# A change to a kernel

A Trainium2 kernel in Tile. Each change is traced through the code before it is run; then its result is given, and at the end why.

## The inputs

From the reference program:

~~~python
kernel_name = 'mk_sandwich_d1_jaxref_r4_343e3b'
_drawn_inputs = setup_inputs
def setup_inputs(seed: int=0):
    np.random.seed(seed)
    _w = jnp.asarray
    def _L0_attn_setup():
        import jax, jax.numpy as jnp
        import numpy as np
        H = 16
        G = 4
        THETA = 10000.0
        def _rope(x, cos, sin):
            x0 = x[..., ::2]
            x1 = x[..., 1::2]
            r0 = x0 * cos - x1 * sin
            r1 = x0 * sin + x1 * cos
            return jnp.stack([r0, r1], axis=-1).reshape(x.shape)
        key = jax.random.key(seed)
        ks = jax.random.split(key, 5)
        B, S, D = (2, 512, 256)
        return {'x': jax.random.normal(ks[0], (B, S, D), jnp.float32), 'Wq': jax.random.normal(ks[1], (D, D), jnp.float32) * 0.02, 'Wk': jax.random.normal(ks[2], (D, D // G), jnp.float32) * 0.02, 'Wv': jax.random.normal(ks[3], (D, D // G), jnp.float32) * 0.02, 'Wo': jax.random.normal(ks[4], (D, D), jnp.float32) * 0.02}
    _L0_attn_in = _L0_attn_setup()
    def _L0_ffn_setup():
        import jax, jax.numpy as jnp
        import numpy as np
        THRESH_FACTOR = 0.7
        def ternary_quantize(w):
            delta = THRESH_FACTOR * jnp.mean(jnp.abs(w))
            return jnp.where(w > delta, 1.0, jnp.where(w < -delta, -1.0, 0.0)).astype(w.dtype)
        key = jax.random.key(seed)
        k1, k2, k3 = jax.random.split(key, 3)
        B, S, D_IN, D_OUT = (8, 1024, 256, 256)
        inp = {'input': jax.random.normal(k1, (B, S, D_IN), dtype=jnp.float32), 'weight': jax.random.normal(k2, (D_OUT, D_IN), dtype=jnp.float32) * (1.0 / np.sqrt(D_IN)), 'alpha': jnp.ones((1,), dtype=jnp.float32), 'bias': jax.random.normal(k3, (D_OUT,), dtype=jnp.float32) * (1.0 / np.sqrt(D_IN))}
        return inp
    _L0_ffn_in = _L0_ffn_setup()
    _d = {'L0_attn_x': _L0_attn_in['x'], 'L0_attn_Wq': _L0_attn_in['Wq'], 'L0_attn_Wk': _L0_attn_in['Wk'], 'L0_attn_Wv': _L0_attn_in['Wv'], 'L0_attn_Wo': _L0_attn_in['Wo'], 'L0_ffn_weight': _L0_ffn_in['weight'], 'L0_ffn_alpha': _L0_ffn_in['alpha'], 'L0_ffn_bias': _L0_ffn_in['bias']}
    _x0 = _d['L0_attn_x']
    _d['L0_attn_x'] = jax.random.normal(jax.random.fold_in(jax.random.key(seed), 1), (8, 1024, 256), dtype=_x0.dtype)
    del _x0
    return _d
def setup_inputs(seed=0):
    import zlib
    import numpy as np
    out = dict(_drawn_inputs(seed))
    spreads = {}
    factors = {'L0_attn_Wq': 3.738, 'L0_attn_Wk': 3.697, 'L0_ffn_bias': 8.0}
    for name, (base, spread) in spreads.items():
        noise = np.random.default_rng([zlib.crc32(name.encode()), seed]).standard_normal(out[name].shape)
        drawn = base * np.exp(spread * noise) if base else spread * noise
        out[name] = jnp.asarray(drawn.astype(out[name].dtype))
    for name, factor in factors.items():
        out[name] = (out[name] * factor).astype(out[name].dtype)
    return out
~~~

## The kernel

This version passes the check below. Parts that the changes do not touch are left out, as marked.

~~~python
from contextlib import ExitStack
import concourse.bass as bass
import concourse.tile as tile
from concourse import mybir
from concourse.masks import make_identity
from concourse._compat import with_exitstack
F32 = mybir.dt.float32
F32R = mybir.dt.float32r
AF = mybir.ActivationFunctionType
ALU = mybir.AluOpType
AX = mybir.AxisListType
PSUM = bass.MemoryType.PSUM
DRAM = bass.MemoryType.DRAM
P = 128
H = 16
HKV = 4
G = H // HKV
HD = 16
UT = 4
UQ = UT * P
# ... lines 21 to 23 left out
def kernel_body(
    ctx: ExitStack,
    tc: tile.TileContext,
    x: bass.AP,
    w_q: bass.AP,
    w_k: bass.AP,
    w_v: bass.AP,
    w_o: bass.AP,
# ... lines 32 to 39 stand in the diff
    B, S, D = x.shape
    DK = HKV * HD
    ROT = D + DK
    QKV = ROT + DK
    ND = D // P
    NK = S // P
    UPB = S // UQ
    NU = B * UPB
    NROW = 3 * HD
# ... lines 49 to 51 left out
    const = ctx.enter_context(tc.tile_pool(name="const", bufs=1))
    xp = ctx.enter_context(tc.tile_pool(name="xp", bufs=2))
    small = ctx.enter_context(tc.tile_pool(name="small", bufs=4))
    work = ctx.enter_context(tc.tile_pool(name="work", bufs=2))
    qkp = ctx.enter_context(tc.tile_pool(name="qkp", bufs=1))
    ep = ctx.enter_context(tc.tile_pool(name="ep", bufs=4))
    avp = ctx.enter_context(tc.tile_pool(name="avp", bufs=5))
    tailp = ctx.enter_context(tc.tile_pool(name="tailp", bufs=1))
    dram = ctx.enter_context(tc.tile_pool(name="dram", bufs=3, space=DRAM))
    ps_mx = ctx.enter_context(tc.tile_pool(name="ps_mx", bufs=2, space=PSUM))
    ps_e = ctx.enter_context(tc.tile_pool(name="ps_e", bufs=3, space=PSUM))
    ps_av = ctx.enter_context(tc.tile_pool(name="ps_av", bufs=1, space=PSUM))
    def load_x(u, tag, bufs):
        b, half = divmod(u, UPB)
        t = xp.tile([P, UT, D], F32, tag=tag, name=f"{tag}_{u}", bufs=bufs)
        src = x[b, half * UQ : (half + 1) * UQ, :].rearrange("(t p) d -> p t d", p=P)
        for ts in (slice(0, 2), slice(2, 4)) if u == 0 else (slice(0, 4),):
# ... lines 69 to 71 left out
    ident = const.tile([P, P], F32, name="ident")
# ... lines 73 to 75 left out
    fill = const.tile([32, 2, P], F32, name="fill")
    for i, value in enumerate((0.0, -1.0)):
        nc.gpsimd.memset(fill[:, i, :], value)
    ident_r = const.tile([P, P], F32R, name="ident_r")
    nc.scalar.copy(ident_r, ident)
    wqkv = tailp.tile([P, ND, QKV], F32, tag="hl0", name="wqkv")
    for src, lo, n in ((w_q, 0, D), (w_k, D, DK), (w_v, ROT, DK)):
# ... lines 83 to 95 stand in the diff
    bias_bc = const.tile([P, D], F32, name="bias_bc")
    nc.sync.dma_start(out=bias_bc, in_=bias.partition_broadcast(P))
    alpha_bc = const.tile([P, 1], F32, name="alpha_bc")
    nc.sync.dma_start(out=alpha_bc, in_=alpha.partition_broadcast(P))
    k_st, v_aug, q_st = [], [], []
    for i in range(2):
        q_st.append(const.tile([P, G, 2, UQ], F32R, name=f"q_st{i}"))
    for i in range(3):
        k_st.append(const.tile([P, 2, S], F32R, name=f"k_st{i}"))
        v_aug.append(const.tile([P, NK, HKV, 32], F32, name=f"v_aug{i}"))
    def fill_rows(st, value, lo, n):
        width = st.shape[1] * st.shape[2] * (st.shape[3] if len(st.shape) > 3 else 1)
        for a in range(2):
            dst = st[64 * a + lo : 64 * a + lo + n].bitcast(F32)
            nc.sync.dma_start(
                out=dst.rearrange("p j c t -> p (j c t)" if len(st.shape) > 3 else "p c t -> p (c t)"),
                in_=fill_d[value : value + 1, 0:width].to_broadcast([n, width]),
            )
    def fill_constant_parts(i):
# ... lines 115 to 122 stand in the diff
        else:
            nc.scalar.copy(hi, src)
    def split_lo(eng, lo, src, hi):
        eng.tensor_tensor(lo, src, hi.bitcast(F32), ALU.subtract)
# ... lines 127 to 138 stand in the diff
            spare[0] += 1
            if spare[0] % 5 < 2:
                return ps_mx.tile(shape, dtype, tag="sm", name=name)
        return ps_e.tile(shape, dtype, tag="se", name=name)
    wt = const.tile([P, ND, D], F32R, name="wt")
    ffn = {}
    def measure():
        ffn["ones"] = work.tile([P, P], F32, tag="qt", name="ones")
        nc.gpsimd.memset(ffn["ones"], 1.0)
        ffn["w"] = tailp.tile([P, ND, D], F32, tag="a0", name="fw")
        nc.sync.dma_start(out=ffn["w"], in_=ffn_w.rearrange("(c p) d -> p c d", p=P))
    def add_up():
        part = ffn["part"] = small.tile([P, 1], F32, tag="part", name="part")
# ... lines 152 to 167 left out
        pt = psum([P, ND, D], "pt_w")
# ... lines 169 to 182 left out
        sc = small.tile([P, 2, 2], F32, tag="lnsc", name="lnsc")[:, :, :n]
# ... lines 184 to 187 left out
    def ln_apply(eng, dst, src, stats):
        mv, sc = stats
        for t in range(src.shape[1]):
# ... lines 191 to 194 left out
            eng.tensor_scalar(
                dst[:, t, :],
                src[:, t, :],
                sc[:, 0, t : t + 1] if eng is nc.gpsimd else mv[:, t, 0:1],
                sc[:, 1, t : t + 1],
                ALU.add if eng is nc.gpsimd else ALU.subtract,
# ... lines 201 to 226 stand in the diff
                self.xn = [xn[:, 2 * p : 2 * p + 2, :] for p in range(2)]
                self.xs = [xs[:, :, 2 * p : 2 * p + 2, :] for p in range(2)]
            else:
                self.xn = [
                    tailp.tile([P, 2, D], F32, tag=f"xn{p}", name=f"xn_{u}_{p}") for p in range(2)
                ]
                self.xs = [
                    ep.tile([P, 2, 2, D], F32R, tag="e", name=f"xs_{u}_{p}") for p in range(2)
                ]
        def stats(self, p):
            self.sc[p] = ln_stats(x_sb[self.u][:, 2 * p : 2 * p + 2, :])
        def norm(self, p, eng=None):
            src = x_sb[self.u][:, 2 * p : 2 * p + 2, :]
            ln_apply(eng or self.eng, self.xn[p], src, self.sc[p])
        def hi(self, p, eng=None):
            split_hi(eng or self.eng, self.xs[p][:, 0], self.xn[p])
        def lo(self, p):
            split_lo(self.eng, self.xs[p][:, 1], self.xn[p], self.xs[p][:, 0])
        def begin(self, p):
            self.stats(p)
            self.norm(p)
            self.hi(p)
# ... lines 249 to 337 stand in the diff
            for a in range(2):
                for band, l in enumerate((0, 0, 1)):
                    row = 64 * a + HD * band
                    nc.sync.dma_start(
# ... lines 342 to 366 stand in the diff
        nc.vector.tensor_scalar(shift, shift, -1.0, None, ALU.mult)
        return sel, selk, shift
# ... lines 369 to 385 stand in the diff
        def q(self, j, p):
# ... lines 387 to 399 stand in the diff
    def stack_queries(u):
        for a in range(2):
            for band, l in enumerate((0, 1, 0)):
# ... lines 403 to 412 stand in the diff
        if u < NU - 1:
            return q_st[u % 2][:, j, r2, :]
        return q_st[u % 2][:, :, r2, j * P : (j + 1) * P]
    def max_half(k, r2):
        i, m = divmod(k, NK)
        u = i // G
        ch, t = divmod(m, UT)
        queries = block_queries(i, r2)
        queries = queries[:, t * P : (t + 1) * P] if u < NU - 1 else queries[:, t]
# ... lines 422 to 424 left out
        sc = ps_mx.tile([P, 2, 512], F32, tag="sm", name=f"sm_{i}_{m}_{r2}")
# ... lines 426 to 441 left out
        hl = mhl[i] = small.tile([P, 2, 2, 2 * UT], F32R, tag="mhl", name=f"mhl_{i}")
        order = "(r t)" if i // G < NU - 1 else "(t r)"
        hi, lo = (hl[:, :, l].rearrange(f"p a {order} -> p t a r", r=2) for l in range(2))
        nc.vector.tensor_copy(hi, mc)
        nc.vector.tensor_tensor(lo, mc, hi.bitcast(F32), ALU.subtract)
    def shift_rows(i):
        hl = mhl.pop(i)
        pm = psum([8 * UT, P], f"pm_{i}", F32R)
        nc.tensor.transpose(pm, hl.rearrange("p a l x -> p (a l x)"), ident_r)
        mh = work.tile([8 * UT, P], F32, tag="mh", name=f"mh_{i}")
        nc.scalar.copy(mh, pm.bitcast(F32))
        n = 4 * UT
        for a in range(2):
            row = 64 * a + NROW
            dst = block_queries(i)[row : row + 2].bitcast(F32)
# ... lines 457 to 463 stand in the diff
        queries = block_queries(i, r2)
        e = es[n, r2] = ep.tile([P, 2, 512], F32, tag="e", name=f"e_{i}_{kt}_{r2}")
        late = n + LEAD >= NSTEP
        if late:
            sc2 = ps_mx.tile([P, 2, 512], F32, tag="sm", name=f"se_{i}_{kt}_{r2}")
        for a in range(2):
            rows = slice(64 * a, 64 * a + 64)
            if late:
                sc = sc2[:, a, :]
            else:
                sc = ps_e.tile([P, 512], F32, tag="se", name=f"se_{i}_{kt}_{r2}_{a}")
# ... lines 475 to 486 left out
    def av_step(n):
# ... lines 488 to 493 left out
        for r in (1, 2, 3, 0):
            nc.tensor.matmul(
# ... lines 496 to 499 left out
                stop=(kt == NK - 1),
            )
        if kt == NK - 1:
            a = av_sb[u, j] = avp.tile([P, UQ], F32, tag="avsb", name=f"avsb_{i}")
            if n < NSTEP - 1:
                nc.scalar.copy(a, av_ps[0])
            else:
# ... lines 507 to 512 stand in the diff
            self.u = u
            self.xr = load_x(u, "xr", 1)
            self.a, self.on, self.hl, self.xt, self.x1, self.sc = {}, {}, {}, {}, {}, {}
        def new(self, what, p):
            shape, dtype = ([P, 2, 2, D], F32R) if what == "hl" else ([P, 2, D], F32)
            return tailp.tile(shape, dtype, tag=f"{what}{p}", name=f"{what}_{self.u}_{p}")
        def eng(self, p):
# ... lines 520 to 555 stand in the diff
                split_hi(nc.gpsimd, hl[:, 0], self.on[p])
# ... lines 557 to 569 stand in the diff
            x1 = self.x1[p] = self.new("x1", p)
            ln_apply(self.eng(p), x1, self.a[p], self.sc[p])
            self.eng(p).tensor_tensor(x1, x1, self.xr[:, self.tiles(p), :], ALU.add)
        def norm(self, p):
            self.on[p] = self.new("xn", p)
            ln_apply(self.eng(p), self.on[p], self.x1[p], self.sc[p])
        def stats_a(self, p):
            self.sc[p] = ln_stats(self.a[p])
            self.add(p)
        def stats_x(self, p):
            self.sc[p] = ln_stats(self.x1[p])
            self.norm(p)
            self.split(p)
        def stats_f(self, p):
            self.sc[p] = ln_stats(self.a[p])
            self.end(p)
        def ffn(self, p):
# ... lines 587 to 595 stand in the diff
                nc.scalar.activation(f, pf, AF.Identity, scale=alpha_bc)
                eng.tensor_tensor(f, f, bias, ALU.add)
            else:
                eng.scalar_tensor_tensor(f, pf, alpha_bc, bias, ALU.mult, ALU.add)
        def end(self, p):
            u, f = self.u, self.a[p]
            ln_apply(self.eng(p), f, f, self.sc[p])
            self.eng(p).tensor_tensor(f, self.x1[p], f, ALU.add)
            b, half = divmod(u, UPB)
            tiles = out[b, half * UQ : (half + 1) * UQ, :].rearrange("(t p) d -> p t d", p=P)
            nc.sync.dma_start(out=tiles[:, self.tiles(p), :], in_=f)
    class LastTail(Tail):
        width = 1
        def __init__(self, u):
            super().__init__(u)
            self.xn = qkp.tile([P, UT, D], F32, tag="xn", name="xn_last", bufs=2)
        def new(self, what, p):
            i = (B - 3) % 3 if what == "x1" else (B - 2) % 3
            if what == "xn":
                return self.xn[:, p : p + 1]
            if what == "hl":
                tile = k_st[i][:, p // 2, (p % 2) * 2 * D : (p % 2 + 1) * 2 * D]
                return tile.rearrange("p (l t d) -> p l t d", l=2, t=1)
            return v_aug[i][:, 2 * p : 2 * p + 2].rearrange("p t r d -> p (t r d)").unsqueeze(1)
        def eng(self, p):
# ... lines 621 to 632 stand in the diff
        sf = sa
        def sx(self, p):
            self.sc[p] = ln_stats(self.x1[p])
        def warm(self, n):
            for _ in range(n):
                nc.tensor.matmul(self.junk, ident_r, k_st[1][:, 0, :UQ], start=True, stop=True)
    todo = {}
    def at(step, f, *args):
        assert step >= -START
        todo.setdefault(step, []).append((f, args))
    projects, tails = {}, {}
    def begin_project(u):
        projects[u] = Project(u, nc.gpsimd)
    def begin_tail(u):
        tails[u] = Tail(u) if u < NU - 1 else LastTail(u)
    def part(of, u, name, *args):
        getattr(of[u], name)(*args)
# ... lines 650 to 665 stand in the diff
        (21, "n", 1), (22, "x", 0), (23, "o", 1), (23, "ffn", 0), (24, "attn", 1),
        (25, "stats_a", 1), (25, "stats_f", 0), (26, "n", 2), (27, "stats_x", 1), (28, "o", 2),
        (29, "attn", 2), (29, "x", 1), (30, "stats_a", 2), (30, "ffn", 1), (31, "stats_f", 1),
# ... lines 669 to 684 stand in the diff
        return lambda: getattr(projects[0], name)(*args)
    def second(name, *args):
        return lambda: getattr(projects[1], name)(*args)
# ... lines 688 to 719 stand in the diff
    for u in range(3, NU):
        start = SPU * (u - 3)
# ... lines 722 to 730 stand in the diff
    for u in range(2, NU):
        at(SPU * (u - 1) + 1, stack_queries, u)
    for u in range(NU - 1):
        start = SPU * (u + 1)
        at(start + 1, begin_tail, u)
        for k, *p in T_PARTS:
            at(start + k, part, tails, u, *p)
# ... lines 738 to 743 left out
        first, end = halves_by(n - 1), halves_by(n)
# ... lines 745 to 769 left out
    due, picks = [], []
    with tc.manual_schedule(engines={E.PE, E.DVE, E.Activation, E.Pool}):
        sels = row_pickers()
        warm.append(ps_av.tile([P, UQ], F32, tag="av", name="warm"))
        keep_warm(11)
        p0 = projects[0] = Project(0, nc.vector)
# ... lines 776 to 789 stand in the diff
        load(2)
# ... lines 791 to 820 stand in the diff
            step(n)
    with tc.manual_schedule(engines={E.PE, E.DVE}):
        for n in range(2, NSTEP + 1):
            step(n)
        assert not todo and not due
    spare[0] = 1
    with tc.manual_schedule(engines={E.PE, E.DVE, E.Activation, E.Pool}):
        last = tails[NU - 1]
        last.junk = ps_av.tile([P, UQ], F32, tag="av", name="junk")
        for name, p in (
# ... lines 831 to 833 left out
            ("stats_f", 3),
        ):
            getattr(last, name)(p)
def _tables(S, D, DK):
    import numpy as np
    inv = np.float32(1.0) / np.float32(10000.0) ** (
# ... lines 840 to 852 stand in the diff
    "L0_attn_Wk",
    "L0_attn_Wv",
    "L0_attn_Wo",
    "L0_ffn_weight",
    "L0_ffn_alpha",
    "L0_ffn_bias",
]
def kernel(**inputs):
    import numpy as np
    import concourse.bacc as bacc
    from concourse.bass_utils import run_bass_kernel_spmd
# ... lines 864 to 871 stand in the diff
        args.append(
            nc.dram_tensor(
                f"in_{name}", a.shape, mybir.dt.from_np(a.dtype), kind="ExternalInput"
            ).ap()
        )
    args.append(nc.dram_tensor("out_x", shape, F32, kind="ExternalOutput").ap())
# ... lines 878 to 881 left out
~~~

## The check

Each version is built for the chip and then run in the instruction-level simulator with its race detector on. The run must end, and the outputs must be finite and agree with the reference within bounds. A version can fail by a data race, a semaphore race, a deadlock, NaN or inf, wrong values, a read of memory that it has not written, or a refusal by the build. The simulator fills memory that was never written with NaN and refuses most reads of bytes that still belong to an earlier tile. Tile gives a tile its slot at its first write; tiles of one tag take their slots in the order in which the code first writes them, while other ready work may be reordered; a deadlock over slots is found when the kernel is built.

## Change 1, to the kernel above

~~~diff
--- before.py
+++ after.py
@@ -32,8 +32,10 @@
     ffn_w: bass.AP,
     alpha: bass.AP,
     bias: bass.AP,
-    cos: bass.AP,
-    sin: bass.AP,
+    cos_q: bass.AP,
+    sin_q: bass.AP,
+    cos_k: bass.AP,
+    sin_k: bass.AP,
     out: bass.AP,
 ):
     nc = tc.nc
@@ -83,13 +85,16 @@
         nc.sync.dma_start(
             out=wqkv[:, :, lo : lo + n], in_=src.rearrange("(c p) n -> p c n", p=P)
         )
-    cos_sb = const.tile([P, NK, ROT // 2], F32, name="cos_sb")
-    sin_sb = const.tile([P, NK, ROT], F32, name="sin_sb")
+    cos_q_sb, sin_q_sb = (const.tile([P, S], F32, name=f"{n}_q_sb") for n in ("cos", "sin"))
+    cos_k_sb = const.tile([P, NK, DK // 2], F32, name="cos_k_sb")
+    sin_k_sb = const.tile([P, NK, DK], F32, name="sin_k_sb")
+    nc.sync.dma_start(out=cos_k_sb, in_=cos_k)
+    nc.sync.dma_start(out=sin_k_sb, in_=sin_k)
     fill_d = dram.tile([2, 32 * P], F32, tag="fill", name="fill_d", bufs=1)
     for half in range(UPB):
-        ts = slice(half * UT, (half + 1) * UT)
-        nc.sync.dma_start(out=cos_sb[:, ts, :], in_=cos[:, ts, :])
-        nc.sync.dma_start(out=sin_sb[:, ts, :], in_=sin[:, ts, :])
+        tok = slice(half * UQ, (half + 1) * UQ)
+        nc.sync.dma_start(out=cos_q_sb[:, tok], in_=cos_q[:, tok])
+        nc.sync.dma_start(out=sin_q_sb[:, tok], in_=sin_q[:, tok])
         if half == 0:
             nc.sync.dma_start(out=fill_d.rearrange("i (p c) -> p i c", p=32), in_=fill)
             x_sb[1] = load_x(1, "x", 2)
@@ -115,8 +120,6 @@
         if i > 0:
             fill_rows(k_st[i], 1, NROW, 64 - NROW)
         nc.gpsimd.memset(v_aug[i], 1.0)
-        if i == 1:
-            fill_rows(q_st[i], 0, NROW, 64 - NROW)
     def split_hi(eng, hi, src):
         if eng is nc.gpsimd:
             eng.tensor_scalar(hi, src, 1.0, 0.0, ALU.mult, ALU.add)
@@ -127,12 +130,12 @@
     def split(eng, hi, lo, src):
         split_hi(eng, hi, src)
         split_lo(eng, lo, src, hi)
-    def split_weights(w, name, eng=None):
-        parts = [const.tile(list(w.shape), F32R, name=name + l) for l in "hl"]
-        split_hi(eng, parts[0], w)
-        yield parts
-        split_lo(nc.gpsimd, parts[1], w, parts[0])
-        yield
+    def parts_of(w, name):
+        return [const.tile(list(w.shape), F32R, name=name + l) for l in "hl"]
+    def by_pairs(w):
+        return w[:, :, :D].rearrange("p c (m e) -> p c e m", e=2)
+    def by_place(w):
+        return w[:, :, :D].rearrange("p c (e m) -> p c e m", e=2)
     spare = [1]
     def psum(shape, name, dtype=F32):
         if spare[0]:
@@ -201,26 +204,33 @@
                 ALU.mult,
             )
     def transposed(src, tag, name, copy=nc.scalar.copy):
-        pt = psum([P, 2, ND, P], f"pt_{name}", F32R)
+        pt = psum([P, ND, 2 * P], f"pt_{name}", F32R)
         for t in range(2):
             for c in range(ND):
-                nc.tensor.transpose(pt[:, t, c, :], src[:, t, c * P : (c + 1) * P], ident_r)
-        dst = work.tile([P, 2, ND, P], F32R, tag=tag, name=name)
+                nc.tensor.transpose(
+                    pt[:, c, t * P : (t + 1) * P], src[:, t, c * P : (c + 1) * P], ident_r
+                )
+        dst = work.tile([P, ND, 2 * P], F32R, tag=tag, name=name)
         copy(dst, pt.bitcast(F32))
         return dst
     TERMS = ((0, 0), (0, 1), (1, 0))
-    def product(out, xt, t, w, terms=TERMS):
+    def chunk(part, c):
+        return part[c] if isinstance(part, list) else part[:, c]
+    def product(out, left, right, terms=TERMS):
         steps = [(i, j, c) for i, j in terms for c in range(ND)]
         for k, (i, j, c) in enumerate(steps):
             nc.tensor.matmul(
-                out, xt[i][:, t, c, :], w[j][:, c, :], start=(k == 0), stop=(k == len(steps) - 1)
-            )
+                out, chunk(left[i], c), chunk(right[j], c), start=(k == 0), stop=(k == len(steps) - 1)
+            )
+    def columns(parts, lo, n=P):
+        return [part[:, :, lo : lo + n] for part in parts]
     dq = {}
     class Project:
         def __init__(self, u, eng):
             self.u, self.eng = u, eng
             self.b, self.half = divmod(u, UPB)
-            self.xt, self.sc, self.rot, self.hl = {}, {}, None, {}
+            self.xt, self.sc, self.hl = {}, {}, {}
+            self.q_rot = self.k_rot = None
             if u not in (1, 2):
                 xn = qkp.tile([P, UT, D], F32, tag="xn", name=f"xn_{u}", bufs=2)
                 xs = qkp.tile([P, 2, UT, D], F32R, tag="hl", name=f"xs_{u}")
@@ -249,89 +259,91 @@
             self.lo(p)
         def x(self, p, l):
             self.xt[p, l] = transposed(self.xs[p][:, l], f"xt{l}", f"xt{l}_{self.u}_{p}")
-        def product(self, t):
-            u, ts = self.u, self.half * UT + t
-            if self.rot is None:
-                self.rot = qkp.tile([P, UT, ROT], F32, tag="xn", name=f"rot_{u}", bufs=2)
-            pq = psum([P, QKV], f"pq_{u}_{t}")
-            product(pq, [self.xt[t // 2, l] for l in range(2)], t % 2, wqkv_s)
-            nc.scalar.copy(self.rot[:, t, :], pq[:, :ROT])
+        def kv(self, p):
+            u, ts = self.u, slice(self.half * UT + 2 * p, self.half * UT + 2 * p + 2)
+            if self.k_rot is None:
+                self.k_rot = qkp.tile([P, UT, DK], F32, tag="k_rot", name=f"k_rot_{u}")
+            pkv = psum([P, 2, 2, DK], f"pkv_{u}_{p}")
+            xt = [self.xt[p, l] for l in range(2)]
+            for t in range(2):
+                product(pkv[:, t], columns(xt, t * P), columns(wqkv_s, D, 2 * DK))
+            nc.scalar.copy(self.k_rot[:, 2 * p : 2 * p + 2, :], pkv[:, :, 0, :])
             nc.scalar.copy(
                 v_aug[self.b % 3][:, ts, :, 0:HD],
-                pq[:, ROT:].rearrange("p (r d) -> p r d", d=HD),
-            )
-        def rotate(self, t, n=1, lo=0, hi=ROT, eng=None):
-            eng, ts = eng or self.eng, slice(self.half * UT + t, self.half * UT + t + n)
-            rot = self.rot[:, t : t + n, lo:hi]
-            t2 = work.tile([P, n, hi - lo], F32, tag="t2", name=f"t2_{self.u}_{t}_{lo}", bufs=3)
+                pkv[:, :, 1, :].rearrange("p t (r d) -> p t r d", d=HD),
+            )
+        def rotate_k(self, eng=None):
+            eng, ts = eng or self.eng, slice(self.half * UT, (self.half + 1) * UT)
+            rot = self.k_rot
+            t2 = work.tile([P, UT, DK], F32, tag="t2k", name=f"t2k_{self.u}", bufs=1)
             for e in range(2):
                 eng.tensor_tensor(
-                    t2[:, :, e::2], rot[:, :, 1 - e :: 2], sin_sb[:, ts, lo + e : hi : 2], ALU.mult
+                    t2[:, :, e::2], rot[:, :, 1 - e :: 2], sin_k_sb[:, ts, e::2], ALU.mult
                 )
             pairs = rot.rearrange("p t (i e) -> p t i e", e=2)
-            eng.tensor_tensor(
-                pairs,
-                pairs,
-                cos_sb[:, ts, lo // 2 : hi // 2]
-                .unsqueeze(3)
-                .to_broadcast([P, n, (hi - lo) // 2, 2]),
-                ALU.mult,
-            )
+            cos = cos_k_sb[:, ts].unsqueeze(3).to_broadcast([P, UT, DK // 2, 2])
+            eng.tensor_tensor(pairs, pairs, cos, ALU.mult)
             eng.tensor_tensor(rot, rot, t2, ALU.add)
-        def p(self, t):
-            self.product(t)
-            self.rotate(t)
-        def parts(self, what):
-            if what not in self.hl:
-                if what == "q":
-                    t = qkp.tile([P, 2, ND, UQ], F32R, tag="hl", name=f"hlq_{self.u}")
-                elif self.u == 1:
-                    t = ep.tile([DK, 2, UQ], F32R, tag="e", name=f"hlk_{self.u}")
-                else:
-                    t = qkp.tile([DK, 2, UQ], F32R, tag="hlk", name=f"hlk_{self.u}")
-                self.hl[what] = t
-            return self.hl[what]
-        def split(self, dst, pt, name, eng):
-            if eng is not nc.vector:
-                qt = work.tile([P, UQ], F32, tag="qt", name=name)[: pt.shape[0]]
-                if len(pt.shape) == 3:
-                    qt = qt.rearrange("p (c k) -> p c k", c=ND)
-                nc.scalar.copy(qt, pt)
-                pt = qt
-            split(eng, dst[:, 0], dst[:, 1], pt)
+        def split_k(self, eng=None):
+            eng = eng or self.eng
+            self.k_parts = qkp.tile([P, UT, 2, DK], F32R, tag="k_parts", name=f"ks_{self.u}")
+            split(eng, self.k_parts[:, :, 0], self.k_parts[:, :, 1], self.k_rot)
+        def k(self):
+            pt = psum([P, UQ], f"ptk_{self.u}", F32R)
+            for t in range(UT):
+                nc.tensor.transpose(
+                    pt[:, t * P : (t + 1) * P],
+                    self.k_parts[:, t].rearrange("p l d -> p (l d)"),
+                    ident_r,
+                )
+            self.hl["k"] = qkp.tile([P, UQ], F32R, tag="hlk", name=f"hlk_{self.u}", bufs=2)
+            nc.scalar.copy(self.hl["k"], pt.bitcast(F32))
+        def q_product(self, p):
+            if self.q_rot is None:
+                self.q_rot = qkp.tile([P, 2, UQ], F32, tag="xn", name=f"q_rot_{self.u}", bufs=2)
+            pq = psum([P, 2, 2 * P], f"pq_{self.u}_{p}")
+            for e in range(2):
+                product(pq[:, e], columns(wqkv_s, e * P), [self.xt[p, l] for l in range(2)])
+            nc.scalar.copy(self.q_rot[:, :, self.tokens(p)], pq)
+        def tokens(self, p):
+            return slice(2 * p * P, 2 * (p + 1) * P)
+        def rotate_q(self, p, eng=None):
+            eng = eng or self.eng
+            ts = slice(self.half * UQ + 2 * p * P, self.half * UQ + 2 * (p + 1) * P)
+            rot = self.q_rot[:, :, self.tokens(p)]
+            t2 = work.tile([P, 2, 2 * P], F32, tag="t2", name=f"t2_{self.u}_{p}")
+            for dst, table in ((t2, sin_q_sb), (rot, cos_q_sb)):
+                factor = table[:, ts].unsqueeze(1).to_broadcast([P, 2, 2 * P])
+                eng.tensor_tensor(dst, rot, factor, ALU.mult)
+            eng.tensor_tensor(rot[:, 0], rot[:, 0], t2[:, 1], ALU.subtract)
+            eng.tensor_tensor(rot[:, 1], rot[:, 1], t2[:, 0], ALU.add)
+        def split_q(self, p, eng=None):
+            if "q" not in self.hl:
+                self.hl["q"] = qkp.tile([P, 2, 2, UQ], F32R, tag="hl", name=f"hlq_{self.u}")
+            hi, lo = (self.hl["q"][:, l, :, self.tokens(p)] for l in range(2))
+            split(eng or self.eng, hi, lo, self.q_rot[:, :, self.tokens(p)])
         def q(self, p):
-            u = self.u
-            pt = psum([P, ND, 2 * P], f"ptq_{u}_{p}")
-            for c in range(ND):
-                for t in range(2):
-                    nc.tensor.transpose(
-                        pt[:, c, t * P : (t + 1) * P],
-                        self.rot[:, 2 * p + t, c * P : (c + 1) * P],
-                        ident,
-                    )
-            tok = slice(2 * p * P, 2 * (p + 1) * P)
-            self.split(self.parts("q")[:, :, :, tok], pt, f"qt_{u}_{p}", self.eng)
-        def k(self, eng=None):
-            u = self.u
-            pt = psum([DK, UQ], f"ptk_{u}")
-            for t in range(UT):
-                nc.tensor.transpose(pt[:, t * P : (t + 1) * P], self.rot[:, t, D:ROT], ident)
-            self.split(self.parts("k"), pt, f"kt_{u}", eng or self.eng)
+            self.q_product(p)
+            self.rotate_q(p)
+            self.split_q(p)
         def q_to_dram(self):
-            dq[self.u] = dram.tile([2, P, ND, UQ], F32, tag="dq", name=f"dq_{self.u}")
+            dq[self.u] = dram.tile([2, D, UQ], F32, tag="dq", name=f"dq_{self.u}")
             nc.sync.dma_start(
-                out=dq[self.u].rearrange("l p c t -> p l c t"),
-                in_=self.parts("q").bitcast(F32),
+                out=dq[self.u].rearrange("l (m e) t -> m l e t", e=2),
+                in_=self.hl["q"].bitcast(F32),
             )
         def k_and_dram(self):
             self.k()
             self.k_over_dram()
             self.q_to_dram()
+        def rotate_split_k(self):
+            self.rotate_k()
+            self.split_k()
         def k_over_dram(self):
             u = self.u
             dk = dram.tile([2, DK, UQ], F32, tag="dk", name=f"dk_{u}")
             nc.sync.dma_start(
-                out=dk.rearrange("l p t -> p l t"), in_=self.parts("k").bitcast(F32)
+                out=dk.rearrange("l p t -> (l p) t"), in_=self.hl["k"].bitcast(F32)
             )
             keys = slice(self.half * UQ, (self.half + 1) * UQ)
             src = dk.rearrange("l (r a d) t -> a l d r t", a=2, d=HD)
@@ -342,25 +354,22 @@
                         out=k_st[self.b % 3][row : row + HD, :, keys].bitcast(F32), in_=src[a, l]
                     )
     def row_pickers():
-        sel = tailp.tile([P, 2, G, P], F32R, tag="hl1", name="sel")
-        nc.vector.memset(sel.bitcast(F32), 0.0)
-        rows = sel.rearrange("p l j (a b d) -> p l j a b d", a=2, d=HD)
-        eye = ident.rearrange("p (a j d) -> p j a d", a=2, d=HD)
-        for j in range(G):
-            nc.vector.tensor_copy(
-                rows[:, 0, j, :, 0:3:2, :],
-                eye[:, j].unsqueeze(2).to_broadcast([P, 2, 2, HD]),
-            )
-            nc.vector.tensor_copy(rows[:, 1, j, :, 1, :], eye[:, j])
-        selk = tailp.tile([DK, 2, 2, P], F32R, tag="a0", name="selk")
-        nc.vector.memset(selk.bitcast(F32), 0.0)
-        rows = selk.rearrange("p l r (a b d) -> p l r a b d", a=2, d=HD)
-        eye = ident[:DK, :DK].rearrange("p (r a d) -> p r a d", a=2, d=HD)
-        for r in range(2):
-            nc.vector.tensor_copy(
-                rows[:, 0, r, :, 0:2, :], eye[:, r].unsqueeze(2).to_broadcast([DK, 2, 2, HD])
-            )
-            nc.vector.tensor_copy(rows[:, 1, r, :, 2, :], eye[:, r])
+        room = q_st[1].rearrange("p j c t -> p (j c t)")
+        n = 4 * G * P
+        sel = room[:, :n].rearrange("p (l e j x) -> p l e j x", l=2, e=2, j=G)
+        selk = room[:, n : n + 2 * P].rearrange("p (r x) -> p r x", r=2)
+        nc.vector.memset(room[:, : n + 2 * P].bitcast(F32), 0.0)
+        half = small.tile([P, P // 2], F32, tag="half", name="half", bufs=1)
+        nc.vector.tensor_tensor(half, ident[:, : P // 2], ident[:, P // 2 :], ALU.add)
+        eye = half.rearrange("p (a j d) -> p j a d", a=2, j=G)
+        for e in range(2):
+            for band, l in enumerate((0, 1, 0)):
+                rows = sel[:, l, e].rearrange("p j (a b d e) -> p j a b d e", a=2, e=2, d=HD // 2)
+                nc.vector.tensor_copy(rows[:, :, :, band, :, e], eye)
+        eye = ident.rearrange("p (l r a d) -> p l r a d", l=2, r=2, a=2)
+        for band, l in enumerate((0, 0, 1)):
+            rows = selk.rearrange("p r (a b d) -> p r a b d", a=2, d=HD)
+            nc.vector.tensor_copy(rows[:, :, :, band, :], eye[:, l])
         shift = const.tile([P, 1], F32, name="shift")
         rows = ident.rearrange("p (a d) -> p a d", a=2)[:, :, NROW:]
         nc.vector.tensor_reduce(shift, rows, AX.XY, ALU.add)
@@ -369,17 +378,9 @@
     class PickRows:
         def __init__(self, sels):
             self.sel, self.selk, self.shift = sels
-        def picked(self, weights, parts, name):
-            ps = psum([P, UQ], name)
-            for l in range(2):
-                nc.tensor.matmul(ps, weights[l], parts[l], start=(l == 0), stop=(l == 1))
-            return ps
         def k(self, u, r):
-            ps = self.picked(
-                [self.selk[:, l, r, :] for l in range(2)],
-                [projects[u].parts("k")[:, l, :] for l in range(2)],
-                f"pk_{u}_{r}",
-            )
+            ps = psum([P, UQ], f"pk_{u}_{r}")
+            nc.tensor.matmul(ps, self.selk[:, r], projects[u].hl["k"], start=True, stop=True)
             nc.scalar.activation(
                 k_st[0][:, r, u * UQ : (u + 1) * UQ], ps, AF.Identity, bias=self.shift
             )
@@ -387,13 +388,14 @@
             ps = psum([P, ND, 2 * P], f"pqs_{j}_{p}")
             tok = slice(2 * p * P, 2 * (p + 1) * P)
             for c in range(ND):
-                for l in range(2):
+                rows = slice(64 * c, 64 * (c + 1))
+                for k, (l, e) in enumerate(((0, 0), (0, 1), (1, 0), (1, 1))):
                     nc.tensor.matmul(
                         ps[:, c],
-                        self.sel[:, l, j, :],
-                        projects[0].parts("q")[:, l, c, tok],
-                        start=(l == 0),
-                        stop=(l == 1),
+                        self.sel[rows, l, e, j, :],
+                        projects[0].hl["q"][rows, l, e, tok],
+                        start=(k == 0),
+                        stop=(k == 3),
                     )
             copy = nc.vector.tensor_copy if j == p == 0 else nc.scalar.copy
             copy(q_st[0][:, j, :, tok], ps)
@@ -403,10 +405,9 @@
                 row = 64 * a + HD * band
                 nc.sync.dma_start(
                     out=q_st[u % 2][row : row + HD].bitcast(F32),
-                    in_=dq[u][l, 64 * a : 64 * a + 64].rearrange("(j d) c t -> d j c t", d=HD),
+                    in_=dq[u][l].rearrange("(c a j d) t -> a d j c t", c=ND, a=2, j=G)[a],
                 )
-        if u > 1:
-            fill_rows(q_st[u % 2], 0, NROW, 2)
+        fill_rows(q_st[u % 2], 0, NROW, 64 - NROW if u == 1 else 2)
     mx = {}
     def block_queries(i, r2=slice(None)):
         u, j = divmod(i, G)
@@ -457,7 +458,7 @@
             if len(dst.shape) == 4:
                 dst = dst.rearrange("l j c t -> l (j c) t")
             nc.sync.dma_start(out=dst, in_=mh[n * a : n * a + n, :])
-    es, av_ps, av_sb = {}, {}, {}
+    es, av_ps, av_sb, d_av = {}, {}, {}, {}
     def exp_half(n, r2):
         i, kt = divmod(n, NK)
         ks = k_st[(i // G // UPB) % 3]
@@ -507,6 +508,10 @@
                 half = UQ // 2
                 nc.scalar.copy(a[:, :half], av_ps[0][:, :half])
                 nc.vector.tensor_copy(a[:, half:], av_ps[0][:, half:])
+            if u < NU - 1:
+                if j == 0:
+                    d_av[u] = dram.tile([2, 2, HKV, 32, UQ], F32, tag="d_av", name=f"d_av_{u}")
+                nc.sync.dma_start(out=d_av[u][j // 2, j % 2], in_=a)
     class Tail:
         width = 2
         def __init__(self, u):
@@ -520,36 +525,26 @@
             return nc.gpsimd
         def copy(self, p):
             return nc.scalar.copy
-        def queries(self, j, t):
-            return av_sb[self.u, j][:, t * P : (t + 1) * P]
         def tiles(self, p):
             return slice(self.width * p, self.width * (p + 1))
-        def normed(self, t):
-            u = self.u
-            p, k = divmod(t, self.width)
-            pt = psum([P, G, HKV, 32], f"po_{u}_{t}")
-            for j in range(G):
-                nc.tensor.transpose(
-                    pt[:, j].rearrange("p r d -> p (r d)"), self.queries(j, t), ident
-                )
-            if self.eng(p) is nc.gpsimd:
-                po = work.tile([P, G, HKV, 32], F32, tag="qt", name=f"pos_{u}_{t}")
-                nc.scalar.copy(po, pt)
-                pt = po
-            rec = small.tile([P, G, HKV], F32, tag="rec", name=f"rec_{u}_{t}")
-            nc.vector.reciprocal(rec, pt[:, :, :, HD])
-            if k == 0:
-                self.on[p] = self.new("xn", p)
-            nc.vector.tensor_tensor(
-                self.on[p][:, k, :].rearrange("p (r j d) -> p j r d", r=HKV, d=HD),
-                pt[:, :, :, 0:HD],
-                rec.unsqueeze(3).to_broadcast([P, G, HKV, HD]),
-                ALU.mult,
-            )
-        def n(self, t):
-            self.normed(t)
-            if t % self.width == self.width - 1:
-                self.split(t // self.width)
+        def fetch(self):
+            for c in range(2):
+                self.on[c], self.a[c] = self.new("xn", c), self.new("a", c)
+                for dst, lo in ((self.on[c], 0), (self.a[c], HD)):
+                    nc.sync.dma_start(
+                        out=dst.rearrange("p t d -> p (t d)"),
+                        in_=d_av[self.u][c, :, :, lo : lo + HD].rearrange("h r d t -> (h r) d t"),
+                    )
+        def o(self, c):
+            nc.vector.reciprocal(self.a[c], self.a[c])
+            nc.gpsimd.tensor_tensor(self.on[c], self.on[c], self.a[c], ALU.mult)
+            self.split(c)
+        def heads(self, t):
+            tok = slice(t * P, (t + 1) * P)
+            return [
+                [self.hl[c][:, l].rearrange("p t d -> p (t d)")[:, tok] for c in range(2)]
+                for l in range(2)
+            ]
         def split(self, p):
             hl = self.hl[p] = self.new("hl", p)
             if self.eng(p) is nc.gpsimd:
@@ -557,13 +552,12 @@
             else:
                 self.copy(p)(hl[:, 0], self.on[p])
             split_lo(self.eng(p), hl[:, 1], self.on[p], hl[:, 0])
-        def o(self, p, l):
+        def x(self, p, l):
             self.xt[p, l] = transposed(self.hl[p][:, l], f"ot{l}", f"ot{l}_{self.u}_{p}")
-        x = o
         def attn(self, p):
             pa = psum([P, self.width, D], f"pa_{self.u}_{p}")
             for t in range(self.width):
-                product(pa[:, t, :], [self.xt[p, l] for l in range(2)], t, wo_s)
+                product(pa[:, t, :], self.heads(self.width * p + t), wo_s)
             self.a[p] = self.new("a", p)
             self.copy(p)(self.a[p], pa)
         def add(self, p):
@@ -587,9 +581,8 @@
             eng = self.eng(p)
             pf = psum([P, self.width, D], f"pf_{self.u}_{p}")
             for t in range(self.width):
-                product(
-                    pf[:, t, :], [self.xt[p, l] for l in range(2)], t, [wt], ((0, 0), (1, 0))
-                )
+                xt = columns([self.xt[p, l] for l in range(2)], t * P)
+                product(pf[:, t, :], xt, [wt], ((0, 0), (1, 0)))
             f = self.a[p] = self.new("a", p)
             bias = bias_bc.unsqueeze(1).to_broadcast([P, self.width, D])
             if eng is nc.gpsimd:
@@ -621,12 +614,34 @@
             return nc.vector if p else nc.gpsimd
         def copy(self, p):
             return nc.vector.tensor_copy if p == 1 else nc.scalar.copy
-        def queries(self, j, t):
-            return av_sb[self.u, t][:, j * P : (j + 1) * P]
+        def heads(self, t):
+            return [self.xt[t, l] for l in range(2)]
+        def n(self, t):
+            pt = psum([P, G, HKV, 32], f"po_{self.u}_{t}")
+            for j in range(G):
+                nc.tensor.transpose(
+                    pt[:, j].rearrange("p r d -> p (r d)"),
+                    av_sb[self.u, t][:, j * P : (j + 1) * P],
+                    ident,
+                )
+            if self.eng(t) is nc.gpsimd:
+                po = work.tile([P, G, HKV, 32], F32, tag="qt", name=f"pos_{self.u}_{t}")
+                nc.scalar.copy(po, pt)
+                pt = po
+            rec = small.tile([P, G, HKV], F32, tag="rec", name=f"rec_{self.u}_{t}")
+            nc.vector.reciprocal(rec, pt[:, :, :, HD])
+            self.on[t] = self.new("xn", t)
+            nc.vector.tensor_tensor(
+                self.on[t][:, 0, :].rearrange("p (j r d) -> p j r d", r=HKV, d=HD),
+                pt[:, :, :, 0:HD],
+                rec.unsqueeze(3).to_broadcast([P, G, HKV, HD]),
+                ALU.mult,
+            )
+            self.split(t)
         def o(self, p):
             xt = transposed(self.hl[p][:, :, 0, :], "ot0", f"ot_{self.u}_{p}", self.copy(p))
             for l in range(2):
-                self.xt[p, l] = xt[:, l : l + 1]
+                self.xt[p, l] = xt[:, :, l * P : (l + 1) * P]
         x = o
         def sa(self, p):
             self.sc[p] = ln_stats(self.a[p])
@@ -650,16 +665,17 @@
     wo_s = []
     def prepare_wo():
         wo = tailp.tile([P, ND, D], F32, tag="hl1", name="wo")
-        nc.sync.dma_start(out=wo, in_=w_o.rearrange("(c p) n -> p c n", p=P))
-        halves = split_weights(wo, "wo", nc.gpsimd)
-        wo_s.extend(next(halves))
-        next(halves)
+        rows = w_o.rearrange("(r c h d) n -> h r d c n", r=HKV, c=2, h=2)
+        for i in range(2 * HKV):
+            nc.sync.dma_start(out=wo[HD * i : HD * (i + 1)], in_=rows[i // HKV, i % HKV])
+        wo_s.extend(parts_of(wo, "wo"))
+        split(nc.gpsimd, *wo_s, wo)
     def load(u):
         x_sb[u] = load_x(u, "x", 2)
     P_PARTS = (
         (6, "begin", 0), (10, "begin", 1),
-        (12, "x", 0, 0), (13, "x", 0, 1), (15, "x", 1, 0), (16, "x", 1, 1), (24, "p", 0),
-        (25, "p", 1), (26, "p", 2), (27, "p", 3), (28, "q", 0), (31, "q", 1), (32, "k_and_dram"),
+        (12, "x", 0, 0), (13, "x", 0, 1), (15, "x", 1, 0), (16, "x", 1, 1), (24, "kv", 0),
+        (25, "kv", 1), (26, "rotate_split_k"), (27, "q", 0), (29, "q", 1), (31, "k_and_dram"),
     )
     L_PARTS = (
         (12, "n", 0), (13, "o", 0), (15, "attn", 0), (16, "stats_a", 0), (19, "stats_x", 0),
@@ -669,16 +685,15 @@
     )
     LATE = {6: 14, 10: 16, 12: 17, 13: 18, 15: 20, 16: 21}
     T_PARTS = (
-        (1, "n", 0), (2, "n", 1), (3, "o", 0, 0), (4, "o", 0, 1), (5, "n", 2), (7, "n", 3),
-        (8, "attn", 0), (9, "stats_a", 0), (9, "o", 1, 0), (10, "o", 1, 1), (11, "attn", 1),
-        (13, "stats_a", 1), (14, "stats_x", 0), (17, "stats_x", 1), (17, "x", 0, 0),
-        (18, "x", 0, 1), (19, "ffn", 0), (20, "x", 1, 0), (21, "stats_f", 0), (21, "x", 1, 1),
-        (23, "ffn", 1), (25, "stats_f", 1),
+        (1, "fetch"), (3, "o", 0), (5, "o", 1), (8, "attn", 0), (9, "attn", 1),
+        (10, "stats_a", 0), (11, "stats_a", 1), (15, "stats_x", 0), (17, "stats_x", 1),
+        (17, "x", 0, 0), (18, "x", 0, 1), (19, "ffn", 0), (20, "x", 1, 0), (21, "stats_f", 0),
+        (21, "x", 1, 1), (23, "ffn", 1), (25, "stats_f", 1),
     )
     warm = []
     def keep_warm(n):
         for _ in range(n):
-            nc.tensor.matmul(warm[0], ident_r, sels[0][:, 0], start=True, stop=True)
+            nc.tensor.matmul(warm[0], ident_r, sels[0][:, 0, 0], start=True, stop=True)
     x_parts = [p for _, *p in P_PARTS[2:6]]
     pick = lambda name, *args: getattr(picks[0], name)(*args)
     def first(name, *args):
@@ -688,32 +703,29 @@
     def third(name, *args):
         return lambda: getattr(projects[2], name)(*args)
     for k, fs in enumerate((
-        [second("x", 1, 0), second("x", 0, 1), first("q", 1), second("product", 0),
-         second("x", 1, 1)],
-        [second("product", 1), second("rotate", 0, 2, D, ROT), (pick, "q", 0, 1),
-         second("product", 2), second("rotate", 2, 1, D, ROT), third("stats", 1),
-         second("product", 3), second("rotate", 3, 1, D, ROT, nc.vector)],
-        [second("k", nc.vector), (keep_warm, 2), second("rotate", 0, 1, 0, D)],
-        [(pick, "k", 1, r) for r in range(2)] + [(keep_warm, 2), third("norm", 0, nc.scalar),
-         third("hi", 0, nc.scalar), second("rotate", 1, 1, 0, D)],
-        [(pick, "q", 1, 0), (pick, "q", 1, 1), (keep_warm, 2), third("lo", 0),
+        [second("x", 0, 1), second("x", 1, 1), second("kv", 0), first("split_q", 1, nc.gpsimd)],
+        [second("kv", 1), (pick, "q", 0, 1), second("rotate_k"), third("stats", 1)],
+        [second("split_k"), (keep_warm, 2), third("norm", 0, nc.scalar),
+         third("hi", 0, nc.scalar)],
+        [second("k"), (pick, "k", 1, 0), (pick, "k", 1, 1), third("lo", 0)],
+        [(pick, "q", 1, 0), (pick, "q", 1, 1), (keep_warm, 2),
          third("norm", 1, nc.scalar), third("hi", 1, nc.scalar), third("lo", 1),
          (fill_constant_parts, 1)],
-        [third("x", 0, 0), (pick, "q", 2, 0), (pick, "q", 2, 1), second("rotate", 2, 1, 0, D)],
-        [third("x", 0, 1), third("x", 1, 0), (pick, "q", 3, 0), second("rotate", 3, 1, 0, D)],
-        [third("x", 1, 1), third("product", 0)],
-        [third("product", 1), (pick, "q", 3, 1)],
-        [third("product", 2), third("rotate", 0)],
-        [third("product", 3), third("rotate", 1)],
-        [second("q", 0)],
-        [second("q", 1), second("q_to_dram"), third("rotate", 2)],
-        [third("rotate", 3)],
-        [(fill_constant_parts, 2), (stack_queries, 1)],
+        [third("x", 0, 0), (pick, "q", 2, 0), (pick, "q", 2, 1)],
+        [third("x", 0, 1), third("x", 1, 0), (pick, "q", 3, 0)],
+        [third("x", 1, 1), (pick, "q", 3, 1)],
+        [second("q_product", 0), second("rotate_q", 0)],
+        [second("q_product", 1), second("split_q", 0)],
+        [third("kv", 0), second("rotate_q", 1)],
+        [third("kv", 1), second("split_q", 1), second("q_to_dram")],
+        [third("rotate_split_k"), (stack_queries, 1)],
+        [third("k"), third("k_over_dram")],
+        [(fill_constant_parts, 2)],
         [],
         [third("q", 0)],
         [],
         [third("q", 1)],
-        [third("k_and_dram")],
+        [third("q_to_dram")],
     )):
         for f in fs:
             at(k - START, *(f if isinstance(f, tuple) else (f,)))
@@ -722,9 +734,11 @@
         late = 10 if u == 3 else 0
         at(start - 3 + late, load, u)
         if u == 3:
-            for k, stage in ((7, measure), (9, prepare_wo), (11, add_up), (13, threshold), (15, ternarize)):
+            for k, stage in (
+                (7, measure), (9, prepare_wo), (11, add_up), (13, threshold), (15, ternarize),
+                (22, transpose_ternary),
+            ):
                 at(k, stage)
-            at(22, transpose_ternary)
         at(start + 3 + late, begin_project, u)
         for k, *p in P_PARTS:
             at(start + (LATE.get(k, k) if u == 3 else k), part, projects, u, *p)
@@ -776,14 +790,16 @@
         p1 = projects[1] = Project(1, nc.gpsimd)
         for p in range(2):
             p0.stats(p)
-        halves = split_weights(wqkv, "wqkv")
-        wqkv_s = next(halves)
+        wqkv_s = parts_of(wqkv, "wqkv")
+        nc.scalar.copy(by_place(wqkv_s[0]), by_pairs(wqkv))
+        nc.scalar.copy(wqkv_s[0][:, :, D:], wqkv[:, :, D:])
         for p in range(2):
             p0.norm(p)
             p0.hi(p)
         for p in range(2):
             p0.lo(p)
-        next(halves)
+        split_lo(nc.gpsimd, wqkv_s[1][:, :, D:], wqkv[:, :, D:], wqkv_s[0][:, :, D:])
+        split_lo(nc.gpsimd, by_place(wqkv_s[1]), by_pairs(wqkv), by_place(wqkv_s[0]))
         fill_constant_parts(0)
         for p in range(2):
             p1.stats(p)
@@ -791,30 +807,30 @@
         p2 = projects[2] = Project(2, nc.gpsimd)
         for p in x_parts:
             part(projects, 0, *p)
-        for t in range(UT):
-            p0.product(t)
+        p0.kv(0)
+        p0.kv(1)
+        p0.q_product(0)
+        p0.rotate_k()
+        p0.split_k()
+        p0.q_product(1)
+        p0.k()
+        p0.rotate_q(0)
+        p0.rotate_q(1, nc.gpsimd)
+        p1.norm(0, nc.scalar)
         keep_warm(4)
-        p0.rotate(0, 1, 0, D)
-        p0.rotate(0, 3, D, ROT)
-        p0.rotate(3, 1, D, ROT, nc.gpsimd)
-        p0.rotate(1, 1, 0, D)
-        p0.rotate(3, 1, 0, D, nc.gpsimd)
-        p0.rotate(2, 1, 0, D)
-        p1.norm(0, nc.scalar)
-        p0.k()
-        p0.q(0)
-        keep_warm(4)
+        p0.split_q(0)
         p1.hi(0, nc.scalar)
         p1.norm(1)
         p1.lo(0)
         spare[0] = 0
         picks.append(PickRows(sels))
-        p1.x(0, 0)
         picks[0].k(0, 0)
         picks[0].q(0, 0)
         picks[0].k(0, 1)
+        p1.x(0, 0)
         p1.hi(1, nc.scalar)
         p1.lo(1)
+        p1.x(1, 0)
         keep_warm(4)
         p2.stats(0)
         for n in range(-START, 2):
@@ -840,13 +856,11 @@
         np.arange(0, D, 2, dtype=np.float32) / np.float32(D)
     )
     ang = np.arange(S, dtype=np.float32)[:, None] * inv[None, :]
-    ang = np.concatenate([ang] + [ang[:, : HD // 2]] * (DK // HD), axis=1)
     c, s = np.cos(ang), np.sin(ang)
-    sin = np.stack([-s, s], axis=-1).reshape(S, D + DK)
-    return [
-        np.ascontiguousarray(a.reshape(S // P, P, -1).transpose(1, 0, 2)).astype(np.float32)
-        for a in (c, sin)
-    ]
+    ck, sk = (np.concatenate([t[:, : HD // 2]] * (DK // HD), axis=1) for t in (c, s))
+    sk = np.stack([-sk, sk], axis=-1).reshape(S, DK)
+    of_k = [t.reshape(S // P, P, -1).transpose(1, 0, 2) for t in (ck, sk)]
+    return [np.ascontiguousarray(t).astype(np.float32) for t in (c.T, s.T, *of_k)]
 _INS = [
     "L0_attn_x",
     "L0_attn_Wq",
@@ -864,8 +878,9 @@
     nc = bacc.Bacc("TRN2", target_bir_lowering=False, num_devices=1)
     given = {name: np.ascontiguousarray(inputs[name]) for name in _INS}
     shape = given["L0_attn_x"].shape
-    cos, sin = _tables(shape[1], shape[2], given["L0_attn_Wk"].shape[1])
-    given["rope_cos"], given["rope_sin"] = cos, sin
+    tables = _tables(shape[1], shape[2], given["L0_attn_Wk"].shape[1])
+    for name, table in zip(("cos_q", "sin_q", "cos_k", "sin_k"), tables):
+        given[f"rope_{name}"] = table
     arrays, args = {}, []
     for name, a in given.items():
         arrays[f"in_{name}"] = a
~~~

### Trace

**Step 1. Hunks in order.**
- Arguments: `cos`, `sin` become `cos_q`, `sin_q`, `cos_k`, `sin_k`.
- Tables: q tables are [128, S], k tables token-major.
- `fill_constant_parts`: the q_st[1] fill is removed; `parts_of`, `by_pairs`, `by_place` are new.
- `transposed`: now [P, ND, 256], tags xt0/xt1/ot0/ot1 in `work`. `product` takes two generic operands.
- `Project`: `kv`, `rotate_k`, `split_k`, `k`, `q_product`, `rotate_q`, `split_q`; tags k_rot, t2k, k_parts, hlk (bufs 2), xn, hl, t2.
- `q_to_dram`, `k_over_dram`: new DRAM views.
- `row_pickers`: sel and selk move into q_st[1]. `PickRows`: K=128 for k, K=64 halves for q.
- `stack_queries`: new view, wider fill for u == 1.
- `av_step`: DMA to d_av. `Tail`: `fetch`, `o`, `heads`. `LastTail.n`: feature order (j r d).
- `prepare_wo`: permuted rows. P_PARTS, T_PARTS, start schedule, prologue, `_tables` and argument names change.

**Step 2. Tables and q layout.** `by_place` puts feature 2m+e at column e*128+m. `q_product` yields row m, plane e, 256 tokens. `c.T` is [128, S], one angle per m. The rotation forms r0 = x0·cos − x1·sin and r1 = x1·cos + x0·sin, as the reference does. PSUM `pq` is 2*256*4 = 2048 bytes, one bank, with the two accumulation groups run one after the other.

**Step 3. Are the pickers right?** `half[p, x]` is 1 where p % 64 == x. With m = 64c+32a+8j+d, the head is m//8 = 8c+4a+j, so the KV head is 2c+a. The output column is a*64 + band*16 + 2d + e. Query bands are (0,1,0), key bands (0,0,1). `selk` reads l*64 + r*32 + a*16 + d, matching `k_parts` laid out (l d). sel and selk take 2048+256 of 4096 columns in q_st[1]. `stack_queries(1)` comes at list entry 12, after the last pick at entry 7, and writes rows 0–47 and 48–63 of each half, so every row is rewritten. Values agree.

**Step 4. New attention path.** `a` has partitions (r, 32). v_aug is 1.0 beyond column 16, so rows 16–31 hold the denominator sixteen times. `fetch` produces partitions (h, r, d), 2*4*16 = 128, and 512 tokens. The DMA pairs differently shaped views of equal count: 8*16*512 = 128*512. The mh store of the passing kernel likewise pairs [2, 2, 512] with [16, 128]. `wo` rows sit at HD*(4h+r)+d, chunk c, from feature (r c h d), which matches. `LastTail` writes (j r d), the same order with j = 2c+h. Consistent.

**Step 5. Slots of hl, xn, hlk.** hl (one slot): xs_0, hlq_0, hlq_1, hlq_2. hlq_0 is last read by `pick q(3,1)` at entry 7, and hlq_1 is first written by `split_q(0)` at entry 9. xn (two slots): xn_0, q_rot_0, q_rot_1, q_rot_2, each old tile finished in time. hlk_2 at entry 13 follows the `pick k` reads at entry 3. These close on the schedule itself.

**Step 6. Slots of xt0 and xt1.** `dst = work.tile([P, ND, 2 * P], F32R, tag=tag, name=name)` passes no bufs, and the pool is `tile_pool(name="work", bufs=2)`. Each of the two tags therefore has two slots.
- Project 0 writes xt{l}_0_0 and xt{l}_0_1. `kv(0)`, `kv(1)`, `q_product(0)` and `q_product(1)` read them in the prologue, before `p1.x(0, 0)` and `p1.x(1, 0)`. Both xt0 slots become free in time.
- Project 1 writes xt0_1_0 and xt0_1_1 in the prologue, and xt1_1_0 and xt1_1_1 at entry 0. All four slots are full.
- Entries 0 and 1 run `second("kv", 0)` and `second("kv", 1)`. Are these the last readers? No: entry 8 has `second("q_product", 0)` and entry 9 `second("q_product", 1)`, both multiplying by `self.xt[p, l]`.
- Entry 5 has `third("x", 0, 0)`, whose tile xt0_2_0 needs the slot of xt0_1_0. Entry 6 has `x(0,1)` and `x(1,0)`, entry 7 `x(1,1)`. All four need slots whose last reader stands at entry 8 or 9.

The removed code ran all four `second("product", t)` calls in entries 0 and 1, so its project 1 tiles were free by entry 5.

**Step 7. Can the engines get around the wait?** PE order is manual in both blocks. `spare[0] = 0` sends every `psum(...)` to `ps_e`, tag se, three slots. The PE must issue the four transpose groups of project 2 (pt_xt0_2_0, pt_xt1_2_0, pt_xt0_2_1, pt_xt1_2_1) before it reaches entry 8. Each group's bank is freed only by `copy(dst, pt)`, and each copy waits for an xt slot held for `q_product` of project 1.
- With ACT order also manual, the copy for xt0_2_0 blocks ACT. The q_st copies behind it do not run, and PE stops once the three se slots fill (pt, pqs_2_0, pqs_2_1).
- START's value is left out. If these entries fell at step 2 or later, ACT could be reordered, yet three stuck pt tiles fill all se slots. The fourth pt can get none, and `q_product` comes after it on PE.

Both cases close a cycle: xt slot → PE `q_product` → PE transpose → se slot → ACT copy → xt slot. No printed line frees a slot earlier. The steady schedule does not show this, since each later project reads its tiles with kv at 24, 25 and q at 27, 29 before the next project's `x`.

**Step 8. PickRows.q on the array.** `rows = slice(64 * c, 64 * (c + 1))` contracts partitions 0–63 for c = 0 and 64–127 for c = 1, and both write `ps[:, c]` in one 2 KiB bank. The Trainium skill's PSUM page says different row tiles must not access one bank at the same time, and that software has to keep them apart. In the printed lines only PE queue order separates the fourth and fifth matmuls. `exp_half` and `max_half` give each half its own bank. This is a second, real hazard, but it is seen only if the kernel gets built and run.

**Step 9. Space.** Tables shrink from 5+10 KiB to 8+3 KiB per partition; sel and selk leave tailp tags. k_rot and k_parts add a few KiB. Full total not formable from the printed lines.

**Step 10. Weighing.** The arithmetic and layouts trace correctly. The xt slot cycle holds on every schedule that respects the PE order, and it is found when the kernel is built, ahead of any race from step 8. The expected first failure is a deadlock over the xt0/xt1 slots, at project 2's transposes.

Verdict before the run: it deadlocks (chance of passing: 6 in 100).

### Result

The version deadlocked.

~~~text
DeadlockException: Deadlock detected!
Tile xr_1_3265 (needed by I-3266, InstDMACopy from kernel.py::71) is waiting for a slot of tag 'xr' of pool 'xp' (bufs=1); all of that tag's slots are held by xr_0_2009.
Tile x_5_3125 (needed by I-3126, InstDMACopy from kernel.py::71) is waiting for a slot of tag 'x' of pool 'xp' (bufs=2); all of that tag's slots are held by x_3_1052, x_4_1869.
Tile xt0_2_0_587 (needed by I-588, InstTensorCopy from kernel.py::214) is waiting for a slot of tag 'xt0' of pool 'work' (bufs=2); all of that tag's slots are held by xt0_1_0_381, xt0_1_1_390.
Tile pt_xt1_2_0_617 (needed by I-618, InstMatmult from kernel.py::210) is waiting for a slot of tag 'se' of pool 'ps_e' (bufs=3); all of that tag's slots are held by pqs_2_0_589, pqs_2_1_599, pt_xt0_2_0_582.
If the tiles on a line above must be live at the same time, raise bufs= for their tag or give some of them another tag.
  line 893, in kernel: with tile.TileContext(nc, schedule_with_timeline_sim=True) as tc:
~~~

## Trying a fix

Steps 6 and 7: `xt0_2_0_587` waits on `xt0_1_0_381` and `xt0_1_1_390`, still owed to project 1's `q_product`; `pt_xt1_2_0_617` lacks an se slot. Moving those products before project 2's transposes suffices, without space. Step 8's shared bank is mended too: one PSUM tile per row half.

~~~diff
--- before.py
+++ after.py
@@ -386,5 +386,5 @@
             )
         def q(self, j, p):
-            ps = psum([P, ND, 2 * P], f"pqs_{j}_{p}")
+            ps = [psum([P, 2 * P], f"pqs_{j}_{p}_{c}") for c in range(ND)]
             tok = slice(2 * p * P, 2 * (p + 1) * P)
             for c in range(ND):
@@ -392,5 +392,5 @@
                 for k, (l, e) in enumerate(((0, 0), (0, 1), (1, 0), (1, 1))):
                     nc.tensor.matmul(
-                        ps[:, c],
+                        ps[c],
                         self.sel[rows, l, e, j, :],
                         projects[0].hl["q"][rows, l, e, tok],
@@ -399,5 +399,6 @@
                     )
             copy = nc.vector.tensor_copy if j == p == 0 else nc.scalar.copy
-            copy(q_st[0][:, j, :, tok], ps)
+            for c in range(ND):
+                copy(q_st[0][:, j, c, tok], ps[c])
     def stack_queries(u):
         for a in range(2):
@@ -709,12 +710,12 @@
          third("hi", 0, nc.scalar)],
         [second("k"), (pick, "k", 1, 0), (pick, "k", 1, 1), third("lo", 0)],
-        [(pick, "q", 1, 0), (pick, "q", 1, 1), (keep_warm, 2),
+        [(pick, "q", 1, 0), (pick, "q", 1, 1), second("q_product", 0), (keep_warm, 2),
          third("norm", 1, nc.scalar), third("hi", 1, nc.scalar), third("lo", 1),
          (fill_constant_parts, 1)],
-        [third("x", 0, 0), (pick, "q", 2, 0), (pick, "q", 2, 1)],
+        [second("q_product", 1), third("x", 0, 0), (pick, "q", 2, 0), (pick, "q", 2, 1)],
         [third("x", 0, 1), third("x", 1, 0), (pick, "q", 3, 0)],
         [third("x", 1, 1), (pick, "q", 3, 1)],
-        [second("q_product", 0), second("rotate_q", 0)],
-        [second("q_product", 1), second("split_q", 0)],
+        [second("rotate_q", 0)],
+        [second("split_q", 0)],
         [third("kv", 0), second("rotate_q", 1)],
         [third("kv", 1), second("split_q", 1), second("q_to_dram")],
~~~

Project 1's last xt readers now stand at entries 4 and 5, ahead of the transposes that reuse each slot. `q_rot_1` takes the xn slot of `xn_0`, finished in the prologue, so the move adds no SBUF. Each query pick now needs two of the three se slots, both drained by copies with no later dependence. The left-out `step` and a DMA view or race hidden behind the deadlock remain the risks. Chance of passing: 72 in 100.

The patched version was refused by the build.

~~~text
ValueError: Unable to balance aps with more than 3 dims for APs q_st1_128 and dq_1_829 with shapes [16, 8, 1, 512] and [16, 4, 2, 512]; aps [[4096, 16], [512, 8], [1, 1], [1, 512]] and [[512, 16], [8192, 4], [65536, 2], [1, 512]]
  Generated at kernel.py:407
  line 894, in kernel: with tile.TileContext(nc, schedule_with_timeline_sim=True) as tc:
~~~

### A second try, on top of the first

The deadlock no longer shows; the build now refuses a DMA that it hid. In `stack_queries` the output `q_st1_128` is [16, 4, 2, 512] over d, j, c, t, with j and c merged to [512, 8]. Change 1 made `dq` [2, D, UQ] and its view `(c a j d) t`: d steps 512, j 16*512 = 8192, c 128*512 = 65536. There j and c cannot merge, nor c and t as in the old [2, P, ND, UQ], so d, j, c, t leave four dims against the limit of three. A repair must fix c per transfer. Storing c innermost again would give `q_to_dram` the extra dim instead. The other new views, `k_over_dram`, `fetch`, the `d_av` store and `prepare_wo`, each reduce to three dims or fewer.

~~~diff
--- before.py
+++ after.py
@@ -405,8 +405,9 @@
             for band, l in enumerate((0, 1, 0)):
                 row = 64 * a + HD * band
-                nc.sync.dma_start(
-                    out=q_st[u % 2][row : row + HD].bitcast(F32),
-                    in_=dq[u][l].rearrange("(c a j d) t -> a d j c t", c=ND, a=2, j=G)[a],
-                )
+                src = dq[u][l].rearrange("(c a j d) t -> a c d j t", c=ND, a=2, j=G)
+                for c in range(ND):
+                    nc.sync.dma_start(
+                        out=q_st[u % 2][row : row + HD, :, c, :].bitcast(F32), in_=src[a, c]
+                    )
         fill_rows(q_st[u % 2], 0, NROW, 64 - NROW if u == 1 else 2)
     mx = {}
~~~

Each transfer now pairs [16, 4, 512] with [16, 4, 512]: steps 4096, 1024, 1 in SBUF and 512, 8192, 1 in DRAM. That is three dims, the form of the passing `k_st` loads. Twelve transfers replace six per call and cover the same bytes. `fetch` has not been shown to build; its 8 by 16 by 512 split resembles the `mh` store. A later slot cycle, a race or an SBUF overflow could still appear. Chance of passing: 66 in 100.

The patched version passed the check.

The run confirms the reordering and the transfers split by `c`; the patched version was not run on a chip. The patch cures both faults. It gives up running project 1's `q_product` calls after project 2's transposes, and `PickRows.q` now holds two of three `se` slots per call. No run tested the separate PSUM tiles of the row halves alone, so step 8's hazard is not proven by these results. The second try's claim that a repair must fix `c` per transfer is too strong: fixing `j` instead leaves `d`, `c` and `t`, which is also three dims.

## Why change 1 failed

The first rule, that a tile waits for a free slot of its tag, comes from the message together with the code's `bufs` and fixed PE order. The original kernel was protected by running all four `second("product", t)` calls in entries 0 and 1.

The second rule comes from the build's refusal: a DMA whose two sides need more than three dims after merging cannot be balanced. The old `dq` layout kept `c` and `t` contiguous on the DRAM side, which protected `stack_queries`.

On a chip. The build stops while the instructions are being ordered, so no program exists and nothing reaches a chip.

The trace in hindsight. Steps 6 and 7 decided the first failure, and they hold. START is left out, so step 7 argued both orders; the message fits its first one. Its remark on the steady schedule leans on SPU, which is not printed.

Step 1 lists the new view of `stack_queries` and step 3 follows its rows, but neither counts its dims. Step 4 compares element counts for `fetch`, and equal counts do not settle whether a transfer can be balanced. The view in `stack_queries` has equal counts too and was refused.

The values traced in steps 2 to 4 were borne out when the patched version passed. Step 8's shared bank was never run: the deadlock stopped the first build, and the first try already gave each row half its own tile.

To carry over. When a change delays the last reader of a tile in a hand-ordered schedule, count the slots of its tag and check that neither a fixed engine order nor the slots of another tag make this reader wait for the next owner of its slot. When it changes the layout of either side of a DMA, count the dims of each transfer on both sides after merging.
